# A change to a kernel

A Trainium2 kernel in Tile for eight cores. Each change is traced through the code before it is run; then its result is given, and at the end why.

## The inputs

The reference program's inputs, by name, type and shape, before any split over the cores:

~~~text
x: bfloat16 [8, 512, 32, 32]
L0_conv_Wq: bfloat16 [512, 512]
L0_conv_bq: bfloat16 [512]
L0_conv_Wk: bfloat16 [512, 512]
L0_conv_bk: bfloat16 [512]
L0_conv_Wv: bfloat16 [512, 512]
L0_conv_bv: bfloat16 [512]
L0_conv_Wp: bfloat16 [512, 512]
L0_conv_bp: bfloat16 [512]
L1_conv_g_w: bfloat16 [256, 512]
L1_conv_g_b: bfloat16 [256]
L1_conv_theta_w: bfloat16 [256, 512]
L1_conv_theta_b: bfloat16 [256]
L1_conv_phi_w: bfloat16 [256, 512]
L1_conv_phi_b: bfloat16 [256]
L1_conv_W_w: bfloat16 [512, 256]
L1_conv_W_b: bfloat16 [512]
L1_conv_gamma: bfloat16 [512]
L1_conv_beta: bfloat16 [512]
~~~

## The kernel

This version passes the check below.

~~~python
from contextlib import ExitStack
import concourse.bass as bass
import concourse.tile as tile
from concourse import mybir
from concourse.libnrt import (
    PhysicalAddress,
    get_dma_mask_from_physical,
    logical_to_physical_core_id,
)
from concourse.masks import make_identity
BF = mybir.dt.bfloat16
F32 = mybir.dt.float32
ALU = mybir.AluOpType
ACTF = mybir.ActivationFunctionType
AX = mybir.AxisListType
PE = mybir.EngineType.PE
DVE = mybir.EngineType.DVE
ACT = mybir.EngineType.Activation
POOL = mybir.EngineType.Pool
P = 128
NB = 8
C = 512
N = 1024
HALF = 512
EPS = 1e-5
RZ_LO = 1e30
RZ_HI = 1e20
M_ALL = NB * N
WARM = 8
def input_shard_spec():
    return {"x": (("core_a", "core_b", "hbm"), None, None, None)}
def kernel(tc, ins, outs):
    nc = tc.nc
    with ExitStack() as ctx:
        _emit(ctx, tc, nc, ins, outs[0])
def _emit(ctx, tc, nc, ins, out):
    cp = ctx.enter_context(tc.tile_pool(name="consts", bufs=1))
    wk = ctx.enter_context(tc.tile_pool(name="work", bufs=2))
    psM = ctx.enter_context(tc.tile_pool(name="psM", bufs=2, space=bass.MemoryType.PSUM))
    psS_ctx = tc.tile_pool(name="psS", bufs=3, space=bass.MemoryType.PSUM)
    psS = psS_ctx.__enter__()
    late_pool = []
    pid = nc.partition_id()
    xin = ins["x"][:].rearrange("b (k p) h w -> p (b k) (h w)", p=P)
    x = cp.tile([P, 4, N], BF, name="x")
    wkT = cp.tile([P, 4, C], BF, name="wkT")
    wqT = cp.tile([P, 4, C], BF, name="wqT")
    wvT = cp.tile([P, 4, C], BF, name="wvT")
    wpT = cp.tile([P, 4, C], BF, name="wpT")
    tpwT = cp.tile([P, 4, C], BF, name="tpwT")
    gwT = cp.tile([P, 4, 256], BF, name="gwT")
    wwT = cp.tile([P, 2, C], BF, name="wwT")
    gwN = cp.tile([P, 2, C], BF, name="gwN")
    def wload(dst, src, lo, hi, base=0):
        nc.sync.dma_start_transpose(out=dst[:, :, base + lo:base + hi], in_=src[lo:hi, :])
    def col(name, key, k, eng):
        t = cp.tile([P, k], BF, name=name + "_b")
        eng.dma_start(out=t[:], in_=ins[key][:].rearrange("(k p) -> p k", p=P))
        return t
    warm = cp.tile([P, HALF], BF, name="warm")
    nc.vector.memset(warm[:], 0.0)
    wload(wkT, ins["L0_conv_Wk"], 0, 128)
    def xload(eng, k, hh):
        eng.dma_start(out=x[:, k:k + 2, hh * HALF:(hh + 1) * HALF], in_=xin[:, k:k + 2, hh * HALF:(hh + 1) * HALF])
    for k, hh in ((0, 0), (2, 0), (0, 1)):
        xload(nc.scalar, k, hh)
    wload(wqT, ins["L0_conv_Wq"], 0, 128)
    xload(nc.sync, 2, 1)
    bv = cp.tile([P, C], BF, name="bv")
    nc.scalar.dma_start(out=bv[:], in_=ins["L0_conv_bv"][:].unsqueeze(0).broadcast_to([P, C]))
    wload(wvT, ins["L0_conv_Wv"], 0, 256)
    wload(wkT, ins["L0_conv_Wk"], 128, 256)
    wload(wqT, ins["L0_conv_Wq"], 128, 256)
    wload(wkT, ins["L0_conv_Wk"], 256, 512)
    wload(wqT, ins["L0_conv_Wq"], 256, 512)
    wload(wvT, ins["L0_conv_Wv"], 256, 512)
    wload(wpT, ins["L0_conv_Wp"], 0, 512)
    wload(tpwT, ins["L1_conv_theta_w"], 0, 256)
    wload(tpwT, ins["L1_conv_phi_w"], 0, 256, base=256)
    wload(gwT, ins["L1_conv_g_w"], 0, 256)
    wload(wwT, ins["L1_conv_W_w"], 0, 512)
    nc.sync.dma_start(out=gwN[:], in_=ins["L1_conv_g_w"][:].rearrange("(k p) c -> p k c", p=P))
    ident = cp.tile([P, P], BF, name="ident")
    make_identity(nc, ident[:])
    bk_b = col("bk", "L0_conv_bk", 4, nc.gpsimd)
    bq_b = col("bq", "L0_conv_bq", 4, nc.gpsimd)
    ones = cp.tile([P, P], BF, name="ones")
    nc.gpsimd.memset(ones[:], 1.0)
    mhalf = cp.tile([P, 1], F32, name="mhalf")
    nc.gpsimd.memset(mhalf[:], -0.5)
    late = [("bp", "L0_conv_bp", 4), ("gb", "L1_conv_g_b", 2), ("wb", "L1_conv_W_b", 4),
            ("gamma", "L1_conv_gamma", 4), ("beta", "L1_conv_beta", 4)]
    late_b = [col(n, k, w, nc.sync) for n, k, w in late]
    tpb = cp.tile([P, C], BF, name="tpb")
    nc.sync.dma_start(out=tpb[:, 0:256], in_=ins["L1_conv_theta_b"][:].unsqueeze(0).broadcast_to([P, 256]))
    nc.sync.dma_start(out=tpb[:, 256:512], in_=ins["L1_conv_phi_b"][:].unsqueeze(0).broadcast_to([P, 256]))
    def cast(name, t):
        f = cp.tile([P, t.shape[1]], F32, name=name)
        nc.vector.tensor_copy(f[:], t[:])
        return f
    K = [cp.tile([P, N], BF, name=f"K{p}") for p in range(4)]
    V = cp.tile([P, 8, 8, 66], BF, name="V")
    nc.gpsimd.memset(V[:, :, :, 64:65], 1.0)
    oT = cp.tile([P, 4, 8, P], BF, name="oT")
    O = [cp.tile([P, 4, HALF], BF, name=f"O{h}") for h in range(2)]
    x1 = [cp.tile([P, 4, HALF], BF, name=f"x1_{h}") for h in range(2)]
    tp = [cp.tile([P, C], BF, name=f"tp{i}") for i in range(8)]
    g = [cp.tile([P, 2, HALF], BF, name=f"g{h}") for h in range(2)]
    rz = cp.tile([P, 8, 8], F32, name="rz")
    z = [cp.tile([P, N], BF, name=f"z{j}") for j in range(4)]
    st = [cp.tile([P, 2, 2], F32, name=f"st{j}") for j in range(4)]
    zall = [cp.tile([P, 7, N], BF, name=f"zall{j}") for j in range(4)]
    stall = [cp.tile([P, 8, 2, 2], F32, name=f"stall{j}") for j in range(4)]
    Q = {}
    E = {}
    AVs = {}
    def mtile():
        return psM.tile([P, 512], F32, name="pm", tag="pm")
    def bank():
        return psS.tile([P, 2, 512], F32, name="s", tag="s")
    turn = [0]
    def tbank():
        turn[0] += 1
        if late_pool and turn[0] % 4:
            return late_pool[0].tile([P, 512], F32, name="t", tag="t", bufs=6)
        return mtile()
    def acc(pm, ops, lo=0, hi=None):
        n = len(ops)
        for k in range(lo, n if hi is None else hi):
            nc.tensor.matmul(pm, lhsT=ops[k][0], rhs=ops[k][1], start=k == 0, stop=k == n - 1)
    def kops(p, h):
        return [(wkT[:, k, p * P:(p + 1) * P], x[:, k, h * HALF:(h + 1) * HALF]) for k in range(4)]
    def e_K(pm, p, h):
        nc.vector.tensor_scalar(out=K[p][:, h * HALF:(h + 1) * HALF], in0=pm,
                                scalar1=bk[:, p:p + 1], scalar2=None, op0=ALU.add)
    def u_K(p, h):
        pm = mtile()
        acc(pm[:], kops(p, h))
        e_K(pm[:], p, h)
    def qops(p, h):
        return [(wqT[:, k, p * P:(p + 1) * P], x[:, k, h * HALF:(h + 1) * HALF]) for k in range(4)]
    def e_Q(pm, p, h):
        Q[(p, h)] = q = wk.tile([P, HALF], BF, name="Q", tag="Q", bufs=3)
        nc.vector.tensor_scalar(out=q[:], in0=pm, scalar1=bq[:, p:p + 1], scalar2=None, op0=ALU.add)
    def u_Q(p, h):
        pm = mtile()
        acc(pm[:], qops(p, h))
        e_Q(pm[:], p, h)
    def vstep(pm, mb, c):
        acc(pm, [(x[:, k, mb * P:(mb + 1) * P], wvT[:, k, c * 256:(c + 1) * 256]) for k in range(4)])
    def e_V(pm, mb, c):
        nc.vector.tensor_tensor(
            out=V[:, mb:mb + 2, 4 * c:4 * c + 4, 0:64], in0=pm.rearrange("p (m h d) -> p m h d", m=2, d=64),
            in1=bv[:, c * 256:(c + 1) * 256].rearrange("p (h d) -> p h d", d=64).unsqueeze(1).broadcast_to([P, 2, 4, 64]),
            op=ALU.add)
    def new_E(p, h):
        E[(p, h)] = wk.tile([P, 8, 2, HALF], BF, name="E", tag="E", bufs=2)
    def qk(p, h, m):
        if m == 0:
            new_E(p, h)
        s = bank()
        q = Q[(p, h)]
        for j in range(2):
            nc.tensor.matmul(s[:, j, :], lhsT=K[p][64 * j:64 * j + 64, m * P:(m + 1) * P],
                             rhs=q[64 * j:64 * j + 64, :], start=True, stop=True)
        return s
    def ex(s, p, h, m):
        nc.scalar.activation(out=E[(p, h)][:, m, :, :], in_=s[:], func=ACTF.Exp, scale=0.125)
    def avv(pm):
        return pm[:, 0:260].rearrange("p (b d) -> p b d", d=65)
    def m_AV(pm, p, h, j, nbs):
        e = E[(p, h)]
        for nb in nbs:
            acc(avv(pm)[:, nb, :], [(e[:, m, j, nb * P:(nb + 1) * P], V[:, m, 2 * p + j, 0:65]) for m in range(8)])
    def e_AV(pm, p, h, j):
        hd = 2 * p + j
        r = rz[:, hd, 4 * h:4 * h + 4]
        nc.vector.reciprocal(out=r, in_=avv(pm)[:, :, 64])
        nc.vector.tensor_tensor(out=oT[:, p, 4 * h:4 * h + 4, j * 64:j * 64 + 64], in0=avv(pm)[:, :, 0:64],
                                in1=r.unsqueeze(2).broadcast_to([P, 4, 64]), op=ALU.mult)
    def u_AV(p, h, j):
        pm = tbank()
        m_AV(pm, p, h, j, range(4))
        e_AV(pm, p, h, j)
    def u_D(p, h):
        nc.sync.dma_start_transpose(out=O[h][:, p, :].rearrange("c (b n) -> c b n", n=P),
                                    in_=oT[:, p, 4 * h:4 * h + 4, :].rearrange("n b c -> n (b c)"))
    def u_T(p, h):
        pm = tbank().bitcast(BF)
        for nb in range(4):
            nc.tensor.transpose(pm[:, nb * P:(nb + 1) * P], oT[:, p, 4 * h + nb, :], ident[:])
        nc.vector.tensor_copy(O[h][:, p, :], pm[:, 0:512])
    def pops(oc, h):
        return [(wpT[:, k, oc * P:(oc + 1) * P], O[h][:, k, :]) for k in range(4)]
    def e_P(pm, oc, h):
        nc.vector.scalar_tensor_tensor(out=x1[h][:, oc, :], in0=pm, scalar=bp[:, oc:oc + 1],
                                       in1=x[:, oc, h * HALF:(h + 1) * HALF], op0=ALU.add, op1=ALU.add)
    def u_P(oc, h):
        pm = tbank()
        acc(pm[:], pops(oc, h))
        e_P(pm[:], oc, h)
    def tops(i):
        h, nb = divmod(i, 4)
        return [(x1[h][:, k, nb * P:(nb + 1) * P], tpwT[:, k, :]) for k in range(4)]
    def e_TP(pm, i):
        nc.vector.tensor_tensor(out=tp[i][:], in0=pm, in1=tpb[:], op=ALU.add)
    def u_TP(i):
        pm = tbank()
        acc(pm[:], tops(i))
        e_TP(pm[:], i)
    def gops(gc, h):
        return [(gwT[:, k, gc * P:(gc + 1) * P], x1[h][:, k, :]) for k in range(4)]
    def e_G(pm, gc, h, act):
        if act:
            nc.scalar.activation(out=g[h][:, gc, :], in_=pm, func=ACTF.Identity, bias=gb[:, gc:gc + 1])
        else:
            nc.vector.tensor_scalar(out=g[h][:, gc, :], in0=pm, scalar1=gb[:, gc:gc + 1], scalar2=None, op0=ALU.add)
    def u_G(gc, h, act=False):
        pm = tbank()
        acc(pm[:], gops(gc, h))
        e_G(pm[:], gc, h, act)
    f = cp.tile([P, 2, 256], BF, name="f")
    okt = cp.tile([P, 64], F32, name="okt")
    cnt = cp.tile([P, 1], F32, name="cnt")
    badp = cp.tile([P, 1], BF, name="badp")
    badc = cp.tile([P, 1], F32, name="badc")
    badall = cp.tile([P, NB], F32, name="badall")
    flag = cp.tile([P, 1], mybir.dt.int32, name="flag")
    a2 = cp.tile([P, 2, C], BF, name="a2")
    A0 = cp.tile([P, 4, P], BF, name="A0")
    wb0 = cp.tile([P, 1], F32, name="wb0")
    def fops(cc):
        return [(tp[i][:, cc * P:(cc + 1) * P], tp[i][:, 256:512]) for i in range(8)]
    def e_f(pm, cc):
        if cc == 0:
            nc.vector.tensor_scalar(out=f[:, cc, :], in0=pm, scalar1=1.0 / N, scalar2=None, op0=ALU.mult)
        else:
            nc.scalar.activation(out=f[:, cc, :], in_=pm, func=ACTF.Copy, scale=1.0 / N)
    def aops(dc, lo, hi):
        return [(f[:, cc, dc * P:(dc + 1) * P], wwT[:, cc, lo:hi]) for cc in range(2)]
    def e_a2(pm, dc, lo, hi):
        if dc == 0:
            nc.vector.tensor_copy(a2[:, dc, lo:hi], pm)
        else:
            nc.scalar.copy(out=a2[:, dc, lo:hi], in_=pm)
    def slow_attention():
        for h in range(2):
            for p in range(4):
                if h == 0:
                    u_K(p, 0)
                    u_K(p, 1)
                u_Q(p, h)
                new_E(p, h)
                q, e = Q[(p, h)], E[(p, h)]
                nc.vector.tensor_scalar(out=q[:], in0=q[:], scalar1=0.125, scalar2=None, op0=ALU.mult)
                for j in range(2):
                    lo, hi = 64 * j, 64 * j + 64
                    for nb in range(4):
                        s = [tbank() for _ in range(2)]
                        nm = wk.tile([P, 2], F32, name="nm", tag="nm")
                        for c in range(2):
                            nc.tensor.matmul(s[c][:], lhsT=q[lo:hi, nb * P:(nb + 1) * P],
                                             rhs=K[p][lo:hi, c * HALF:(c + 1) * HALF], start=True, stop=True)
                            nc.vector.tensor_reduce(out=nm[:, c:c + 1], in_=s[c][:], axis=AX.X, op=ALU.max, negate=True)
                        nc.vector.tensor_tensor(out=nm[:, 0:1], in0=nm[:, 0:1], in1=nm[:, 1:2], op=ALU.min)
                        en = z[nb]
                        for c in range(2):
                            nc.scalar.activation(out=en[:, c * HALF:(c + 1) * HALF], in_=s[c][:], func=ACTF.Exp,
                                                 bias=nm[:, 0:1])
                        pt = tbank().bitcast(BF)
                        for m in range(8):
                            nc.tensor.transpose(pt[:, m * P:(m + 1) * P], en[:, m * P:(m + 1) * P], ident[:])
                        nc.scalar.copy(out=e[:, :, j, nb * P:(nb + 1) * P],
                                       in_=pt[:, 0:1024].rearrange("p (m n) -> p m n", n=P))
                u_AV(p, h, 0)
                u_AV(p, h, 1)
                u_T(p, h)
    def part(opsf, ids, hi):
        pms = []
        for i in ids:
            o = opsf(i)
            pm = tbank()[:, 0:o[0][1].shape[-1]]
            acc(pm, o, 0, hi)
            pms.append(pm)
        return pms
    def rest(opsf, evac, ids, pms, lo):
        for pm, i in zip(pms, ids):
            acc(pm, opsf(i), lo)
            evac(pm, i)
    zpm = []
    def flag_check():
        rzf = rz[:].rearrange("p a b -> p (a b)")
        nc.vector.tensor_scalar(out=okt[:], in0=rzf, scalar1=RZ_LO, scalar2=None, op0=ALU.is_ge)
        nc.vector.scalar_tensor_tensor(out=okt[:], in0=rzf, scalar=RZ_HI, in1=okt[:], op0=ALU.is_le, op1=ALU.mult,
                                       accum_out=cnt[:])
        nc.vector.tensor_scalar(out=badp[:], in0=cnt[:], scalar1=64.0, scalar2=None, op0=ALU.is_lt)
    def flag_sum():
        pm = tbank()
        nc.tensor.matmul(pm[:, 0:1], lhsT=ones[:], rhs=badp[:], start=True, stop=True)
        nc.vector.tensor_copy(badc[:], pm[:, 0:1])
    def tail(first):
        p1, eP1 = (lambda oc: pops(oc, 1)), (lambda pm, oc: e_P(pm, oc, 1))
        if first:
            pa = part(p1, (0, 1), 3)
            u_T(3, 1)
            flag_check()
            pa += part(p1, (2, 3), 3)
            rest(p1, eP1, range(4), pa, 3)
        else:
            for oc in range(4):
                for h in range(2):
                    u_P(oc, h)
            for i in range(4):
                u_TP(i)
        pa = part(tops, (4, 5), 3)
        rest(tops, e_TP, (4, 5), pa, 3)
        u_TP(6)
        u_TP(7)
        if first:
            flag_sum()
        for cc in range(2):
            pm = part(fops, (cc,), 8)[0]
            e_f(pm, cc)
        zpm[:] = [tbank() for _ in range(2)]
        for h in range(2):
            nc.tensor.matmul(zpm[h][:], lhsT=ident[:], rhs=x1[h][:, 0, :], start=True, stop=False)
        for dc in range(2):
            pm = part(lambda d: aops(d, 0, P), (dc,), 2)[0]
            e_a2(pm, dc, 0, P)
        gpm = tbank()
        acc(gpm[:], gops(0, 0), 0, 2)
        for i in range(2):
            pm = tbank()
            for k in range(2):
                acc(pm[:, k * P:(k + 1) * P],
                    [(gwN[:, dc, (2 * i + k) * P:(2 * i + k + 1) * P], a2[:, dc, 0:P]) for dc in range(2)])
            src = pm[:, 0:2 * P].rearrange("p (k c) -> p k c", k=2)
            if i == 0:
                nc.vector.tensor_copy(A0[:, 0:2, :], src)
            else:
                nc.scalar.copy(out=A0[:, 2:4, :], in_=src)
        pm = tbank()
        acc(pm[:, 0:1], [(a2[:, dc, 0:P], late_b[1][:, dc:dc + 1]) for dc in range(2)])
        nc.vector.tensor_tensor(out=wb0[:], in0=pm[:, 0:1], in1=wb[:, 0:1], op=ALU.add)
        acc(gpm[:], gops(0, 0), 2)
        e_G(gpm[:], 0, 0, True)
    def a2_rest():
        for dc in range(2):
            pm = tbank()[:, 0:C - P]
            acc(pm, aops(dc, P, C))
            e_a2(pm, dc, P, C)
    def zstage(js):
        for j in js:
            if j == 1:
                a2_rest()
                u_G(1, 0, act=True)
                u_G(0, 1, act=True)
                u_G(1, 1, act=True)
            if j == 0:
                pms, bias = zpm, wb0[:]
            else:
                pms, bias = [tbank() for _ in range(2)], wb[:, j:j + 1]
                for h in range(2):
                    nc.tensor.matmul(pms[h][:], lhsT=ident[:], rhs=x1[h][:, j, :], start=True, stop=False)
            for h in range(2):
                pm = pms[h][:]
                if j == 0:
                    ops = [(A0[:, k, :], x1[h][:, k, :]) for k in range(4)]
                else:
                    ops = [(a2[:, dc, j * P:(j + 1) * P], g[h][:, dc, :]) for dc in range(2)]
                for i, (l, r) in enumerate(ops):
                    nc.tensor.matmul(pm, lhsT=l, rhs=r, start=False, stop=i == len(ops) - 1)
                zs = z[j][:, h * HALF:(h + 1) * HALF]
                sq = wk.tile([P, HALF], BF, name="sq", tag="sq")
                if j == 0 and h == 1:
                    nc.vector.tensor_scalar(out=zs, in0=pm, scalar1=bias, scalar2=0.0, op0=ALU.add,
                                            op1=ALU.add, accum_out=st[j][:, 0, h:h + 1])
                    nc.vector.scalar_tensor_tensor(out=sq[:], in0=zs, scalar=1.0, in1=zs, op0=ALU.mult, op1=ALU.mult,
                                                   accum_out=st[j][:, 1, h:h + 1])
                else:
                    nc.scalar.activation(out=zs, in_=pm, func=ACTF.Identity, bias=bias,
                                         accum_out=st[j][:, 0, h:h + 1])
                    nc.scalar.activation(out=sq[:], in_=pm, func=ACTF.Square, bias=bias,
                                         accum_out=st[j][:, 1, h:h + 1])
    def split(ops, evac, cost):
        box = []
        def one():
            box.append(mtile())
            acc(box[0][:, 0:ops()[0][1].shape[-1]], ops(), 0, 2)
        def two():
            o = ops()
            pm = box[0][:, 0:o[0][1].shape[-1]]
            acc(pm, o, 2)
            evac(pm)
        return [(cost / 2, one), (cost / 2, two)]
    def av1(p, h, j, last):
        box = []
        def one():
            box.append(mtile())
            m_AV(box[0], p, h, j, (0, 1))
        def two():
            m_AV(box[0], p, h, j, (2, 3))
            e_AV(box[0], p, h, j)
            if last:
                u_D(p, h)
        return [(0.58, one), (0.58, two)]
    def av_(p, h):
        return av1(p, h, 0, False) + av1(p, h, 1, True)
    def Us(ops, evac):
        return split(ops, evac, 1.05)
    def UK_(p, h):
        return Us(lambda: kops(p, h), lambda pm: e_K(pm, p, h))
    def UQ_(p, h):
        return Us(lambda: qops(p, h), lambda pm: e_Q(pm, p, h))
    def UP(oc, h):
        return Us(lambda: pops(oc, h), lambda pm: e_P(pm, oc, h))
    def UTP(i):
        return Us(lambda: tops(i), lambda pm: e_TP(pm, i))
    def UV(mb, c):
        box = []
        def one():
            box.append(mtile())
            vstep(box[0][:, 0:256], mb, c)
        def two():
            vstep(box[0][:, 256:512], mb + 1, c)
            e_V(box[0][:], mb, c)
        return [(0.53, one), (0.53, two)]
    VA = [UV(mb, 0) for mb in (0, 2, 4, 6)]
    VB = [UV(mb, 1) for mb in (0, 2, 4, 6)]
    memo = {}
    def once(fn):
        def get(*a):
            if (fn, a) not in memo:
                memo[(fn, a)] = fn(*a)
            return memo[(fn, a)]
        return get
    av, UK, UQ = once(av_), once(UK_), once(UQ_)
    fill = {
        0: UK(1, 0) + UK(1, 1) + UQ(1, 0) + VA[0] + VA[1] + VA[2] + VA[3],
        1: UK(2, 0) + UK(2, 1) + UQ(2, 0) + VB[0] + av(0, 0),
        2: UK(3, 0) + UK(3, 1) + UQ(3, 0) + VB[1] + VB[2] + av(1, 0),
        3: VB[3] + UQ(0, 1) + av(2, 0),
        4: UQ(1, 1) + av(3, 0) + UQ(2, 1),
        5: UQ(3, 1) + av(0, 1) + UP(0, 0) + UP(1, 0),
        6: UP(2, 0) + UP(3, 0) + av(1, 1) + UTP(0) + UTP(1),
        7: UTP(2) + av(2, 1),
    }
    units = []
    for kk in range(8):
        total = sum(c for c, _ in fill[kk])
        at = 0.0
        for c, u in fill[kk]:
            at += c
            units.append((8 * kk + 8.0 * at / total - 0.01, u))
    units += [(64, lambda: u_TP(3))]
    with tc.manual_schedule(engines={PE, DVE, ACT}):
        wps = bank()
        for i in range(WARM):
            nc.tensor.matmul(wps[:, i % 2, :], lhsT=warm[:, 0:P], rhs=warm[:], start=True, stop=True)
        bk = cast("bk", bk_b)
        bq = cast("bq", bq_b)
        u_K(0, 0)
        u_Q(0, 0)
        u_K(0, 1)
        done = 0
        cast_late = False
        for t0 in range(0, 64, 3):
            ts = [(t // 8 % 4, t // 32, t % 8) for t in range(t0, min(t0 + 3, 64))]
            ss = [qk(*t) for t in ts]
            for s, t in zip(ss, ts):
                ex(s, *t)
            if t0 >= 15 and not cast_late:
                cast_late = True
                bp, gb, wb, gamma, beta = [cast(n, t) for (n, _, _), t in zip(late, late_b)]
                nc.vector.tensor_scalar(out=gamma[:], in0=gamma[:], scalar1=float(M_ALL) ** 0.5, scalar2=None,
                                        op0=ALU.mult)
            while done < len(units) and units[done][0] <= min(t0 + 3, 64):
                units[done][1]()
                done += 1
        psS_ctx.__exit__(None, None, None)
        late_pool.append(ctx.enter_context(tc.tile_pool(name="psT", bufs=1, space=bass.MemoryType.PSUM)))
        u_AV(3, 1, 0)
        u_AV(3, 1, 1)
        tail(True)
        zstage((0, 1, 2, 3))
    gate = cp.tile([P, 3], BF, name="gate")
    nc.gpsimd.tensor_copy(gate[:], O[1][:, 0:3, HALF - 1])
    near = (1, 2, 3)
    engines = {}
    p0 = logical_to_physical_core_id(0, 0)
    for r in range(1, NB):
        engines[r] = get_dma_mask_from_physical(logical_to_physical_core_id(r, 0), p0).bit_count()
    def exchange(first):
        shared = [t[:] for t in zall] + [t[:, 0:7] for t in stall] + ([badall[:]] if first else [])
        with tc.collective(replica_groups=[list(range(NB))], shared_outs=shared, sems=14 if first else 13) as cc:
            s_st, s_a, s_b, s_loc = cc.sems[0:4], cc.sems[4:8], cc.sems[8:12], cc.sems[12]
            if first:
                cc.remote_dma_broadcast_einops(badall[:].unsqueeze(2), badc[:], remote_sem=cc.sems[13],
                                               repeat="R p f -> S p R f")
            for arm in tc.SwitchCoreId([POOL], n=128):
                me = int(arm) % 128
                r = arm.logical % 8
                dst = logical_to_physical_core_id(arm.logical - r, arm.node_id_4)
                pa = PhysicalAddress.from_phys(dst, node_id=arm.node_id_4)
                if r == 0:
                    cc.wait_entry_barrier(synchronizes=shared)
                    continue
                mask = get_dma_mask_from_physical(me, dst)
                to = dict(pid=pa.pnc, routing_id=pa.rid, dma_engine_mask=mask, local_sem=s_loc)
                for j in range(4):
                    cc.remote_dma(stall[j][:, r - 1], st[j][:], remote_sem=s_st[j], **to)
                    cc.remote_dma(zall[j][:, r - 1, :], z[j][:], remote_sem=(s_a if r in near else s_b)[j], **to)
                cc.wait_inc(s_loc, 8 * mask.bit_count(), acquire_for_writing=[t[:] for t in st + z],
                            block_collective=True)
            n_st = sum(engines.values())
            n_a = sum(engines[r] for r in near)
            n_b = n_st - n_a
            if first:
                cc.wait_inc(cc.sems[13], 16, acquire=[badall[:]])
                nc.vector.tensor_reduce(out=flag[:], in_=badall[:], axis=AX.X, op=ALU.max)
            with tc.If(pid == 0):
                ov = out[:].rearrange("b (k p) h w -> k p b (h w)", p=P)
                with tc.manual_schedule(engines={DVE, POOL}):
                    for j in range(4):
                        nc.vector.tensor_copy(stall[j][:, 7], st[j][:])
                        cc.wait_inc(s_st[j], n_st, acquire=[stall[j][:, 0:7]])
                        tot = wk.tile([P, 2], F32, name="tot", tag="tot")
                        nc.vector.tensor_reduce(out=tot[:], in_=stall[j][:].rearrange("p r s h -> p s r h"),
                                                axis=AX.XY, op=ALU.add)
                        var = wk.tile([P, 1], F32, name="var", tag="var")
                        nc.vector.scalar_tensor_tensor(out=var[:], in0=tot[:, 0:1], scalar=1.0 / M_ALL, in1=tot[:, 0:1],
                                                       op0=ALU.mult, op1=ALU.mult)
                        nc.vector.scalar_tensor_tensor(out=var[:], in0=tot[:, 1:2], scalar=M_ALL * EPS, in1=var[:],
                                                       op0=ALU.add, op1=ALU.subtract)
                        rstd = wk.tile([P, 1], F32, name="rstd", tag="rstd")
                        nc.gpsimd.tensor_tensor(out=rstd[:], in0=var[:], in1=mhalf[:], op=ALU.pow)
                        mg = wk.tile([P, 1], F32, name="mg", tag="mg")
                        nc.vector.scalar_tensor_tensor(out=mg[:], in0=tot[:, 0:1], scalar=1.0 / M_ALL,
                                                       in1=gamma[:, j:j + 1], op0=ALU.mult, op1=ALU.mult)
                        sc = wk.tile([P, 2], F32, name="sc", tag="sc")
                        nc.vector.tensor_tensor(out=sc[:, 0:1], in0=rstd[:], in1=gamma[:, j:j + 1], op=ALU.mult)
                        nc.vector.scalar_tensor_tensor(out=sc[:, 1:2], in0=rstd[:], scalar=mg[:],
                                                       in1=beta[:, j:j + 1], op0=ALU.mult, op1=ALU.subtract)
                        for b in range(NB):
                            if b == 1:
                                cc.wait_inc(s_a[j], n_a, acquire=[zall[j][:, 0:3, :]])
                            if b == 4:
                                cc.wait_inc(s_b[j], n_b, acquire=[zall[j][:, 3:7, :]])
                            src = z[j][:] if b == 0 else zall[j][:, b - 1, :]
                            dst = K[j][:] if b == 0 else src
                            w = HALF if j == 0 and b == 0 else N
                            for lo in range(0, N, w):
                                nc.vector.tensor_scalar(out=dst[:, lo:lo + w], in0=src[:, lo:lo + w], scalar1=sc[:, 0:1],
                                                        scalar2=sc[:, 1:2], op0=ALU.mult, op1=ALU.subtract)
                                (nc.sync if first else nc.gpsimd).dma_start(out=ov[j, :, b, lo:lo + w],
                                                                            in_=dst[:, lo:lo + w])
    exchange(True)
    bad = nc.values_load(flag[0:1, 0:1], engines=[PE, DVE, ACT, POOL])
    with tc.If(bad):
        with tc.manual_schedule(engines={PE, DVE, ACT}):
            slow_attention()
            tail(False)
            zstage((0, 1, 2, 3))
        exchange(False)
~~~

## The check

Each version is built for the chip and then run in the instruction-level simulator with its race detector on. The run must end, and the outputs must be finite and agree with the reference within bounds. A version can fail by a data race, a semaphore race, a deadlock, NaN or inf, wrong values, a read of memory that it has not written, or a refusal by the build. The simulator fills memory that was never written with NaN and refuses most reads of bytes that still belong to an earlier tile. Tile gives a tile its slot at its first write; tiles of one tag take their slots in the order in which the code first writes them, while other ready work may be reordered; a deadlock over slots is found when the kernel is built. The race detector takes semaphore waits and drains, with what follows from them, as order. Queue order serves between TensorE's matmuls and transposes, except in the row-tile case below; on another engine it does not order a compute instruction's write after an earlier compute instruction's read, whatever the distance. It also counts as data races, when nothing orders them, two engines on one PSUM bank and 32-partition quadrant, reads included; two matmuls from different row tiles of one tiling mode into one bank and quadrant; and two Pool instructions in which different Q7 cores both read or both write the same 16 partitions, the cores being counted from each operand's start partition. A wait on an engine's compute instruction covers its earlier compute instructions. Most reads of SBUF or PSUM bytes last written under another tensor's name are refused, padding included.

## Change 1, to the kernel above

~~~diff
--- before.py
+++ after.py
@@ -48,7 +48,6 @@
     wvT = cp.tile([P, 4, C], BF, name="wvT")
     wpT = cp.tile([P, 4, C], BF, name="wpT")
     tpwT = cp.tile([P, 4, C], BF, name="tpwT")
-    gwT = cp.tile([P, 4, 256], BF, name="gwT")
     wwT = cp.tile([P, 2, C], BF, name="wwT")
     gwN = cp.tile([P, 2, C], BF, name="gwN")
     def wload(dst, src, lo, hi, base=0):
@@ -77,7 +76,6 @@
     wload(wpT, ins["L0_conv_Wp"], 0, 512)
     wload(tpwT, ins["L1_conv_theta_w"], 0, 256)
     wload(tpwT, ins["L1_conv_phi_w"], 0, 256, base=256)
-    wload(gwT, ins["L1_conv_g_w"], 0, 256)
     wload(wwT, ins["L1_conv_W_w"], 0, 512)
     nc.sync.dma_start(out=gwN[:], in_=ins["L1_conv_g_w"][:].rearrange("(k p) c -> p k c", p=P))
     ident = cp.tile([P, P], BF, name="ident")
@@ -105,12 +103,11 @@
     O = [cp.tile([P, 4, HALF], BF, name=f"O{h}") for h in range(2)]
     x1 = [cp.tile([P, 4, HALF], BF, name=f"x1_{h}") for h in range(2)]
     tp = [cp.tile([P, C], BF, name=f"tp{i}") for i in range(8)]
-    g = [cp.tile([P, 2, HALF], BF, name=f"g{h}") for h in range(2)]
     rz = cp.tile([P, 8, 8], F32, name="rz")
     z = [cp.tile([P, N], BF, name=f"z{j}") for j in range(4)]
-    st = [cp.tile([P, 2, 2], F32, name=f"st{j}") for j in range(4)]
+    st = [cp.tile([P, 12 if j == 0 else 4], F32, name=f"st{j}") for j in range(4)]
     zall = [cp.tile([P, 7, N], BF, name=f"zall{j}") for j in range(4)]
-    stall = [cp.tile([P, 8, 2, 2], F32, name=f"stall{j}") for j in range(4)]
+    stall = [cp.tile([P, 8, 12 if j == 0 else 4], F32, name=f"stall{j}") for j in range(4)]
     Q = {}
     E = {}
     AVs = {}
@@ -208,17 +205,6 @@
         pm = tbank()
         acc(pm[:], tops(i))
         e_TP(pm[:], i)
-    def gops(gc, h):
-        return [(gwT[:, k, gc * P:(gc + 1) * P], x1[h][:, k, :]) for k in range(4)]
-    def e_G(pm, gc, h, act):
-        if act:
-            nc.scalar.activation(out=g[h][:, gc, :], in_=pm, func=ACTF.Identity, bias=gb[:, gc:gc + 1])
-        else:
-            nc.vector.tensor_scalar(out=g[h][:, gc, :], in0=pm, scalar1=gb[:, gc:gc + 1], scalar2=None, op0=ALU.add)
-    def u_G(gc, h, act=False):
-        pm = tbank()
-        acc(pm[:], gops(gc, h))
-        e_G(pm[:], gc, h, act)
     f = cp.tile([P, 2, 256], BF, name="f")
     okt = cp.tile([P, 64], F32, name="okt")
     cnt = cp.tile([P, 1], F32, name="cnt")
@@ -227,8 +213,8 @@
     badall = cp.tile([P, NB], F32, name="badall")
     flag = cp.tile([P, 1], mybir.dt.int32, name="flag")
     a2 = cp.tile([P, 2, C], BF, name="a2")
-    A0 = cp.tile([P, 4, P], BF, name="A0")
-    wb0 = cp.tile([P, 1], F32, name="wb0")
+    A = [cp.tile([P, 4, P], BF, name=f"A{j}") for j in range(4)]
+    wbz = cp.tile([P, 4], F32, name="wbz")
     def fops(cc):
         return [(tp[i][:, cc * P:(cc + 1) * P], tp[i][:, 256:512]) for i in range(8)]
     def e_f(pm, cc):
@@ -287,7 +273,7 @@
         for pm, i in zip(pms, ids):
             acc(pm, opsf(i), lo)
             evac(pm, i)
-    zpm = []
+    zpm = {}
     def flag_check():
         rzf = rz[:].rearrange("p a b -> p (a b)")
         nc.vector.tensor_scalar(out=okt[:], in0=rzf, scalar1=RZ_LO, scalar2=None, op0=ALU.is_ge)
@@ -321,67 +307,64 @@
         for cc in range(2):
             pm = part(fops, (cc,), 8)[0]
             e_f(pm, cc)
-        zpm[:] = [tbank() for _ in range(2)]
+        ident_z(0)
+        a2_part(0, P)
+        ident_z(1)
+        A_part(0)
+        a2_part(P, 2 * P)
+        z_part(0)
+        A_part(1)
+        a2_part(2 * P, C)
+        z_part(1)
+        A_part(2)
+        ident_z(2)
+        A_part(3)
+        ident_z(3)
+        z_part(2)
+        z_part(3)
+    def ident_z(j):
+        zpm[j] = [tbank() for _ in range(2)]
         for h in range(2):
-            nc.tensor.matmul(zpm[h][:], lhsT=ident[:], rhs=x1[h][:, 0, :], start=True, stop=False)
+            nc.tensor.matmul(zpm[j][h][:], lhsT=ident[:], rhs=x1[h][:, j, :], start=True, stop=False)
+    def a2_part(lo, hi):
         for dc in range(2):
-            pm = part(lambda d: aops(d, 0, P), (dc,), 2)[0]
-            e_a2(pm, dc, 0, P)
-        gpm = tbank()
-        acc(gpm[:], gops(0, 0), 0, 2)
+            pm = tbank()[:, 0:hi - lo]
+            acc(pm, aops(dc, lo, hi))
+            e_a2(pm, dc, lo, hi)
+    def A_part(j):
+        js = slice(j * P, (j + 1) * P)
         for i in range(2):
             pm = tbank()
             for k in range(2):
                 acc(pm[:, k * P:(k + 1) * P],
-                    [(gwN[:, dc, (2 * i + k) * P:(2 * i + k + 1) * P], a2[:, dc, 0:P]) for dc in range(2)])
+                    [(gwN[:, dc, (2 * i + k) * P:(2 * i + k + 1) * P], a2[:, dc, js]) for dc in range(2)])
             src = pm[:, 0:2 * P].rearrange("p (k c) -> p k c", k=2)
-            if i == 0:
-                nc.vector.tensor_copy(A0[:, 0:2, :], src)
-            else:
-                nc.scalar.copy(out=A0[:, 2:4, :], in_=src)
-        pm = tbank()
-        acc(pm[:, 0:1], [(a2[:, dc, 0:P], late_b[1][:, dc:dc + 1]) for dc in range(2)])
-        nc.vector.tensor_tensor(out=wb0[:], in0=pm[:, 0:1], in1=wb[:, 0:1], op=ALU.add)
-        acc(gpm[:], gops(0, 0), 2)
-        e_G(gpm[:], 0, 0, True)
-    def a2_rest():
-        for dc in range(2):
-            pm = tbank()[:, 0:C - P]
-            acc(pm, aops(dc, P, C))
-            e_a2(pm, dc, P, C)
-    def zstage(js):
-        for j in js:
-            if j == 1:
-                a2_rest()
-                u_G(1, 0, act=True)
-                u_G(0, 1, act=True)
-                u_G(1, 1, act=True)
+            if i == 0 and j < 3:
+                nc.vector.tensor_copy(A[j][:, 0:2, :], src)
+                continue
+            if i == 1:
+                acc(pm[:, 2 * P:2 * P + 1], [(a2[:, dc, js], late_b[1][:, dc:dc + 1]) for dc in range(2)])
+            nc.scalar.copy(out=A[j][:, 2 * i:2 * i + 2, :], in_=src)
+            if i == 1:
+                nc.scalar.activation(out=wbz[:, j:j + 1], in_=pm[:, 2 * P:2 * P + 1], func=ACTF.Identity,
+                                     bias=wb[:, j:j + 1])
+    def z_part(j):
+        bias = wbz[:, j:j + 1]
+        for h in range(2):
+            pm = zpm[j][h][:]
+            for k in range(4):
+                nc.tensor.matmul(pm, lhsT=A[j][:, k, :], rhs=x1[h][:, k, :], start=False, stop=k == 3)
+            zs = z[j][:, h * HALF:(h + 1) * HALF]
             if j == 0:
-                pms, bias = zpm, wb0[:]
-            else:
-                pms, bias = [tbank() for _ in range(2)], wb[:, j:j + 1]
-                for h in range(2):
-                    nc.tensor.matmul(pms[h][:], lhsT=ident[:], rhs=x1[h][:, j, :], start=True, stop=False)
-            for h in range(2):
-                pm = pms[h][:]
-                if j == 0:
-                    ops = [(A0[:, k, :], x1[h][:, k, :]) for k in range(4)]
-                else:
-                    ops = [(a2[:, dc, j * P:(j + 1) * P], g[h][:, dc, :]) for dc in range(2)]
-                for i, (l, r) in enumerate(ops):
-                    nc.tensor.matmul(pm, lhsT=l, rhs=r, start=False, stop=i == len(ops) - 1)
-                zs = z[j][:, h * HALF:(h + 1) * HALF]
-                sq = wk.tile([P, HALF], BF, name="sq", tag="sq")
-                if j == 0 and h == 1:
-                    nc.vector.tensor_scalar(out=zs, in0=pm, scalar1=bias, scalar2=0.0, op0=ALU.add,
-                                            op1=ALU.add, accum_out=st[j][:, 0, h:h + 1])
-                    nc.vector.scalar_tensor_tensor(out=sq[:], in0=zs, scalar=1.0, in1=zs, op0=ALU.mult, op1=ALU.mult,
-                                                   accum_out=st[j][:, 1, h:h + 1])
-                else:
-                    nc.scalar.activation(out=zs, in_=pm, func=ACTF.Identity, bias=bias,
-                                         accum_out=st[j][:, 0, h:h + 1])
-                    nc.scalar.activation(out=sq[:], in_=pm, func=ACTF.Square, bias=bias,
-                                         accum_out=st[j][:, 1, h:h + 1])
+                nc.vector.bn_stats(out=st[0][:, 6 * h:6 * h + 6], in_=pm)
+                nc.scalar.activation(out=zs, in_=pm, func=ACTF.Identity, bias=bias)
+                continue
+            sq = wk.tile([P, HALF], BF, name="sq", tag="sq")
+            nc.scalar.activation(out=zs, in_=pm, func=ACTF.Identity, bias=bias, accum_out=st[j][:, h:h + 1])
+            nc.scalar.activation(out=sq[:], in_=pm, func=ACTF.Square, bias=bias, accum_out=st[j][:, 2 + h:3 + h])
+        if j == 0:
+            means = st[0][:].rearrange("p (g s) -> p g s", s=3)[:, :, 1]
+            nc.vector.tensor_scalar(out=means, in0=means, scalar1=bias, scalar2=None, op0=ALU.add)
     def split(ops, evac, cost):
         box = []
         def one():
@@ -472,7 +455,7 @@
             if t0 >= 15 and not cast_late:
                 cast_late = True
                 bp, gb, wb, gamma, beta = [cast(n, t) for (n, _, _), t in zip(late, late_b)]
-                nc.vector.tensor_scalar(out=gamma[:], in0=gamma[:], scalar1=float(M_ALL) ** 0.5, scalar2=None,
+                nc.vector.tensor_scalar(out=gamma[:, 1:4], in0=gamma[:, 1:4], scalar1=float(M_ALL) ** 0.5, scalar2=None,
                                         op0=ALU.mult)
             while done < len(units) and units[done][0] <= min(t0 + 3, 64):
                 units[done][1]()
@@ -482,7 +465,6 @@
         u_AV(3, 1, 0)
         u_AV(3, 1, 1)
         tail(True)
-        zstage((0, 1, 2, 3))
     gate = cp.tile([P, 3], BF, name="gate")
     nc.gpsimd.tensor_copy(gate[:], O[1][:, 0:3, HALF - 1])
     near = (1, 2, 3)
@@ -523,19 +505,28 @@
                 with tc.manual_schedule(engines={DVE, POOL}):
                     for j in range(4):
                         nc.vector.tensor_copy(stall[j][:, 7], st[j][:])
+                        if j == 0:
+                            m2 = stall[0][:, 7, 2:3]
+                            nc.vector.tensor_scalar(out=m2, in0=m2, scalar1=M_ALL * EPS, scalar2=None, op0=ALU.add)
                         cc.wait_inc(s_st[j], n_st, acquire=[stall[j][:, 0:7]])
                         tot = wk.tile([P, 2], F32, name="tot", tag="tot")
-                        nc.vector.tensor_reduce(out=tot[:], in_=stall[j][:].rearrange("p r s h -> p s r h"),
-                                                axis=AX.XY, op=ALU.add)
-                        var = wk.tile([P, 1], F32, name="var", tag="var")
-                        nc.vector.scalar_tensor_tensor(out=var[:], in0=tot[:, 0:1], scalar=1.0 / M_ALL, in1=tot[:, 0:1],
-                                                       op0=ALU.mult, op1=ALU.mult)
-                        nc.vector.scalar_tensor_tensor(out=var[:], in0=tot[:, 1:2], scalar=M_ALL * EPS, in1=var[:],
-                                                       op0=ALU.add, op1=ALU.subtract)
                         rstd = wk.tile([P, 1], F32, name="rstd", tag="rstd")
-                        nc.gpsimd.tensor_tensor(out=rstd[:], in0=var[:], in1=mhalf[:], op=ALU.pow)
+                        if j == 0:
+                            nc.vector.bn_aggr(out=tot[:], in_=stall[j][:].rearrange("p r s -> p (r s)"))
+                            mean, var = 1.0, tot[:, 1:2]
+                        else:
+                            nc.vector.tensor_reduce(out=tot[:], in_=stall[j][:].rearrange("p r (s h) -> p s r h", h=2),
+                                                    axis=AX.XY, op=ALU.add)
+                            mean = 1.0 / M_ALL
+                            v = wk.tile([P, 1], F32, name="var", tag="var")
+                            nc.vector.scalar_tensor_tensor(out=v[:], in0=tot[:, 0:1], scalar=1.0 / M_ALL,
+                                                           in1=tot[:, 0:1], op0=ALU.mult, op1=ALU.mult)
+                            nc.vector.scalar_tensor_tensor(out=v[:], in0=tot[:, 1:2], scalar=M_ALL * EPS, in1=v[:],
+                                                           op0=ALU.add, op1=ALU.subtract)
+                            var = v[:]
+                        nc.gpsimd.tensor_tensor(out=rstd[:], in0=var, in1=mhalf[:], op=ALU.pow)
                         mg = wk.tile([P, 1], F32, name="mg", tag="mg")
-                        nc.vector.scalar_tensor_tensor(out=mg[:], in0=tot[:, 0:1], scalar=1.0 / M_ALL,
+                        nc.vector.scalar_tensor_tensor(out=mg[:], in0=tot[:, 0:1], scalar=mean,
                                                        in1=gamma[:, j:j + 1], op0=ALU.mult, op1=ALU.mult)
                         sc = wk.tile([P, 2], F32, name="sc", tag="sc")
                         nc.vector.tensor_tensor(out=sc[:, 0:1], in0=rstd[:], in1=gamma[:, j:j + 1], op=ALU.mult)
@@ -560,5 +551,4 @@
         with tc.manual_schedule(engines={PE, DVE, ACT}):
             slow_attention()
             tail(False)
-            zstage((0, 1, 2, 3))
         exchange(False)
~~~

### Trace

1. The diff in order.
 - `gwT` and its load go, and `g`, `gops`, `e_G` and `u_G` go.
 - `st[0]` becomes [P,12] and the other `st` become [P,4]; `stall` follows with an 8-row middle dimension.
 - `A0`/`wb0` become four `A[j]` and `wbz` [P,4]; `zpm` becomes a dict of PSUM pairs.
 - The end of `tail` becomes a fixed sequence of `ident_z`, `a2_part`, `A_part` and `z_part`, all drawing PSUM from `tbank()` (tag "pm" bufs=2, tag "t" bufs=6).
 - `z_part(0)` takes statistics with `bn_stats`.
 - The `gamma` scale covers columns 1:4 only.
 - `zstage` calls go.
 - `exchange` gets `bn_aggr` for j == 0, with EPS put into one group.

2. Removed names. Does anything still read `gwT`, `g`, `A0` or `wb0`? `A_part` reads `gwN`, `a2`, `late_b[1]` and `wb`; `z_part` reads `A[j]`, `x1` and `wbz`. `gb` is still cast but has no reader, which is harmless. Nothing printed refers to a removed name.

3. Statistics for j == 0. `bn_stats` writes `st[0][:, 6*h:6*h+6]`, taken here as two groups of three (count, mean, count times variance); the Trainium skill does not describe this instruction. The code's own view `"p (g s) -> p g s", s=3` with index 1 as the mean fits that: four groups, 12 values. Both halves are written before `means` is shifted by the bias. In `exchange`, `stall[0][:, 7, 2:3]` is the third value of group 0, so adding `M_ALL * EPS` raises the aggregated variance by EPS over 8192 elements. `gamma[:, 0]` unscaled then suits `rstd` of a true variance, and `mean = 1.0` suits a true mean. For j > 0, columns 0,1 hold sums and 2,3 squares; `"p r (s h) -> p s r h", h=2` sums each. The arithmetic agrees.

4. Exchange sizes. `stall[j][:, r - 1]` is [P,12] or [P,4], equal to `st[j][:]`; `stall[j][:, 7]` matches too. The number of remote DMAs is still two per j, so `8 * mask.bit_count()` and `n_st` stand. The counts close.

5. PSUM turns up to the new code. `tbank` does `turn[0] += 1` and takes psT only if `late_pool and turn[0] % 4`; otherwise it returns `mtile()`, which has two slots. Which turns fall on the two-slot tag? Within the attention loop, `split`, `av1` and `UV` call `mtile()` directly and leave `turn` alone. Only `u_TP(3)`, at 64, calls `tbank`: turn 1. Then:
 - `u_AV(3,1,0)` and `u_AV(3,1,1)`: 2, 3.
 - `part(p1, (0, 1), 3)`: 4 (pm), 5.
 - `u_T(3, 1)`: 6.
 - `part(p1, (2, 3), 3)`: 7, 8 (pm).
 - `part(tops, (4, 5), 3)`: 9, 10.
 - `u_TP(6)`, `u_TP(7)`: 11, 12 (pm).
 - `flag_sum`: 13.
 - `fops` for cc 0 and 1: 14, 15.

 Turns 4 and 8 are evacuated by `rest`, and turn 12 by `e_TP`, all issued before the new sequence. Both "pm" slots can therefore be had at turn 16.

6. Turns in the new sequence.
 - `ident_z(0)`: 16 (pm) for h=0, 17 (t) for h=1. The matmuls use `stop=False`; the tiles stay live until `z_part(0)`.
 - `a2_part(0, P)`: 18, 19 (t), evacuated at once.
 - `ident_z(1)`: 20 (pm) for h=0, 21 (t). Live until `z_part(1)`.
 - `A_part(0)`: 22, 23 (t), evacuated at once.
 - `a2_part(P, 2 * P)`: dc=0 is turn 24, and 24 % 4 == 0, so it is `mtile()`; dc=1 would be 25.

 At turn 24 the two "pm" slots hold `zpm[0][0]` and `zpm[1][0]`. Both have later accessors: `z_part(0)` accumulates into the first and then reads it with `bn_stats` and the Identity activation; `z_part(1)` does the same for the second with ACT.

7. Can one of those slots free before the turn-24 matmul? The first write of turn 24 is the `acc(pm, aops(0, P, 2P))` matmul on PE. It needs a release of turn 16 or 20. Turn 16's release needs `nc.tensor.matmul(pm, lhsT=A[j][:, k, :], ...)` from `z_part(0)`, which the code issues on PE after `a2_part(P, 2 * P)`. Turn 20's release is later still, and `z_part(1)` also needs `A_part(1)`, which needs `a2[:, :, P:2P]` from this very `a2_part`. The block is under `tc.manual_schedule(engines={PE, DVE, ACT})`, which holds PE to the written order, so `z_part(0)` cannot be moved ahead. The wait closes on itself.

8. Did the earlier version have the same hold? There, turn 16 was `zpm[0]`, turn 20 was `gpm`, and turn 24 came in `a2_rest`. By then `e_G` had drained turn 20, and the j == 0 part of `zstage` had read turn 16. The new order differs by putting a second long-lived pair on turn 20 and a new tile on turn 24 before either is consumed.

9. Could the six "t" slots help? No: the choice is made in Python by the turn number, so turn 24 belongs to tag "pm" whatever is free in psT, where only 17 and 21 are held for long.

10. Remaining places. In `A_part` the extra group in column 256 starts after the two earlier groups are complete; `start=True` clears bits rather than data, so the finished columns stay readable. `bn_stats` and the activation both read the same bank on two engines, but Tile serializes two engines on one bank of a tensor. In `exchange`, `rstd` on Pool reads `tot[:, 1:2]` from SBUF, which is legal.

11. Weighing. The statistics, sizes and semaphore counts appear consistent. The slot cycle at turn 24 depends on no timing and arises in the first `tail(True)`, so it is met while the kernel is built. The forecast is a slot deadlock: turn 24 waits for a slot held by `zpm[0][0]` and `zpm[1][0]`, whose consumers are queued behind it on PE.

Verdict before the run: it deadlocks (chance of passing: 5 in 100).

### Result

The version deadlocked.

~~~text
concourse.bass_interp.DeadlockException: Deadlock detected!
Tile pm_1421 (needed by I-1422, InstMatmult from kernel.py::127) is waiting for a slot of tag 'pm' (without tag= or offset=, a tile's tag is its name) of pool 'psM' (bufs=2); all of that tag's slots are held by pm_1390, pm_1402.
If the tiles on a line above must be live at the same time, raise bufs= for their tag or give some of them another tag.
Core 0, ins I-1423, InstMatmult from kernel.py::127 deadlocked waiting for instruction I-1422, InstMatmult from kernel.py::127 to start in instruction I-1423
Core 0, ins I-1424, InstTensorCopy from kernel.py::229 deadlocked waiting for instruction I-1423, InstMatmult from kernel.py::127 to complete in instruction I-1424
Core 0, ins I-1426, InstMatmult from kernel.py::127 deadlocked waiting for instruction I-1423, InstMatmult from kernel.py::127 to start in instruction I-1426
Core 0, ins I-1428, InstTensorCopy from kernel.py::231 deadlocked waiting for instruction I-1427, InstMatmult from kernel.py::127 to complete in instruction I-1428
Core 0, ins I-1429, InstMatmult from kernel.py::356 deadlocked waiting for instruction I-1427, InstMatmult from kernel.py::127 to start in instruction I-1429
Core 0, ins I-1430, InstMatmult from kernel.py::356 deadlocked waiting for instruction I-1429, InstMatmult from kernel.py::356 to start in instruction I-1430
Core 0, ins I-1431, InstMatmult from kernel.py::356 deadlocked waiting for instruction I-1430, InstMatmult from kernel.py::356 to start in instruction I-1431
Core 0, ins I-1433, InstBNStats from kernel.py::359 deadlocked waiting for instruction I-1432, InstMatmult from /opt
~~~

## Trying a fix

Steps 5 to 7 found it. `pm_1421` is turn 24, needed by matmul I-1422 in `a2_part(P, 2 * P)`; `pm_1390` and `pm_1402` are `zpm[0][0]` and `zpm[1][0]`. A repair must issue `z_part(0)` earlier: its operands are ready after `A_part(0)`, while `z_part(1)` needs this `a2_part`.

~~~diff
--- before.py
+++ after.py
@@ -312,6 +312,6 @@
         ident_z(1)
         A_part(0)
+        z_part(0)
         a2_part(P, 2 * P)
-        z_part(0)
         A_part(1)
         a2_part(2 * P, C)
~~~

`z_part(0)` frees turn 16 for turn 24, and turn 28 follows turn 24's copy while turn 20 stays live. Turns 32 and 36 come after `z_part(1)`. In `tail(False)` the sequence starts at turn 272, the same residue modulo 4, so it closes too. No tile or semaphore count changes. The remaining risk is a fault hidden until now in the `bn_stats` and `bn_aggr` path, whose arithmetic looks right. Chance of passing: 86 in 100.

The patched version passed the check.

The run confirms that putting `z_part(0)` before `a2_part(P, 2 * P)` cures the deadlock, and the `bn_stats` path stayed within the check's bounds. It does not show whether the branch `tail(False)` was taken, and the patched version was not run on a chip. Given up is the changed order on PE: the `a2_part` matmuls no longer stand between `A_part(0)` and `z_part(0)`, nor `z_part(0)` between that `a2_part` and `A_part(1)`. That a repair must issue `z_part(0)` earlier was too strict. By the same count, issuing `ident_z(1)` after `a2_part(P, 2 * P)` would also do: turn 20 would be a tile of `A_part(0)`, drained by its copy, and turn 24 would be `zpm[1][0]`. That order was not run.

## Why change 1 failed

The rule, from the code and the message: a tile needs a free slot of its tag at its first write, and under a `tc.manual_schedule` that lists PE no accessor issued later on PE can be moved ahead to free one. `tbank` picks the tag by turn, blind to how long a tile lives. Before the change, `zpm[0]` at turn 16 and `gpm` at turn 20 held both "pm" slots for a while too, but the consumers of both were issued before turn 24.

On a chip. The build stops while the instructions are being ordered, so no program exists and nothing reaches a chip.

The trace in hindsight. Steps 5 to 7 decided it, and they hold: the turns 16, 20 and 24 and the PE order behind them. Step 8 holds too: in the passing kernel turn 20 is `gpm`, drained by `e_G` before turn 24, and turn 16 is read by the j == 0 part of `zstage`. Step 1 is wrong in one detail: `z_part` draws no tile from `tbank()` but uses the pair that `ident_z` drew, as step 6 counts it. Step 3 took the layout of `bn_stats` from the code's own view; the pass of the patched version, with those lines unchanged, supports that reading within the check's bounds. The runs showed no second fault.

To carry over. When a change makes accumulators live longer under a slot choice that rotates by a counter, count the turns and check that no tag is asked for again, ahead of the consumers on an engine kept in order, while long-lived tiles hold all its slots.
